# A change to a kernel

A Trainium2 kernel in raw Bass. Each change is traced through the code before it is run; then its result is given, and at the end why.

## The inputs

The reference program's inputs, by name, type and shape:

~~~text
x: float32 [4, 256, 128]
ctx_1024: float32 [4, 64, 128]
g_xattn: float32 [2]
g_ffn: float32 [2]
L0_xattn_Wq: float32 [128, 128]
L0_xattn_bq: float32 [128]
L0_xattn_Wk: float32 [128, 128]
L0_xattn_bk: float32 [128]
L0_xattn_Wv: float32 [128, 128]
L0_xattn_bv: float32 [128]
L0_ffn_router_w: float32 [8, 128]
L0_ffn_w1: float32 [8, 256, 128]
L0_ffn_w2: float32 [8, 128, 256]
L1_xattn_Wq: float32 [128, 128]
L1_xattn_bq: float32 [128]
L1_xattn_Wk: float32 [128, 128]
L1_xattn_bk: float32 [128]
L1_xattn_Wv: float32 [128, 128]
L1_xattn_bv: float32 [128]
L1_xattn_Wp: float32 [128, 128]
L1_xattn_bp: float32 [128]
L1_ffn_w_gate: float32 [384, 128]
L1_ffn_w_up: float32 [384, 128]
L1_ffn_w_down: float32 [128, 384]
~~~

## The kernel

This version passes the check below. Parts that the changes do not touch are left out, as marked.

~~~python
import numpy as np
D = 128
BATCH, SEQ, CTX = 4, 256, 64
TOKENS = BATCH * SEQ
HALVES = 2
HT = TOKENS // HALVES
TILES = HT // D
BPH = BATCH // HALVES
TPB = SEQ // D
EXPERTS = 8
FC = 2
HEADS, HD = 16, 8
INTER = 384
IC = INTER // D
QBLOCK = 32
NBLK = D // QBLOCK
LN_EPS = 1e-5
QMAX = 32767.0
WQMAX = 7.0
QMIN_SCALE = 1e-12
SIG_STEPS = 65536.0
ROUND = 1.5 * 2.0 ** 23
MAGIC = float(0x5F3759DF)
RS = 0.375 ** 0.5
PA = {"wq": 0, "wkT": 128, "wvT": 256, "ctxT": 384, "rwT": 640, "bq": 648, "bk": 649}
PA_COLS = 650
PB = {"wqT": 0, "wkT": 128, "wvT": 256, "wpT": 384}
PB_COLS = 512
ROW = {"bv0": 0, "bq1": 128, "bk1": 256, "bv1": 384, "bp1": 512, "g": 640}
ROW_COLS = 644
G_XATTN0, G_XATTN1, G_FFN0, G_FFN1 = 0, 1, 2, 3
def build(nc, x, packa, packb, rows, experts, lpbq, gates, out):
# ... lines 33 to 37 left out
    ACT = mybir.ActivationFunctionType
    ALU = mybir.AluOpType
    X = mybir.AxisListType.X
    ctx = ExitStack()
    with ctx:
        def sb(name, shape, dt=f32):
            return ctx.enter_context(nc.sbuf_tensor(name, shape, dt))
        def sem(name):
            return ctx.enter_context(nc.semaphore(name))
        bank = [ctx.enter_context(nc.psum_tensor(f"bank{i}", [128, 512], f32)) for i in range(8)]
# ... lines 48 to 57 left out
        def A(name, n):
            return pa[:, PA[name]:PA[name] + n]
        def B(name):
            return pb[:, PB[name]:PB[name] + D]
        def R(name, n=D):
            return row[0:1, ROW[name]:ROW[name] + n]
# ... lines 64 to 84 left out
        NUM, DEN = D, 2 * HEADS
# ... lines 86 to 104 left out
        NT = HALVES * TILES
# ... lines 106 to 116 left out
        NB = 4
# ... lines 118 to 122 left out
        def buffers(t, start, n):
            return [t[:, k * 512:(k + 1) * 512] for k in range(start, start + n)]
        h_hi, h_lo = buffers(high_parts, 0, NB), buffers(low_parts, 0, NB)
        w_hi, w_lo = buffers(we_hi, 0, EXPERTS), buffers(we_lo, 0, EXPERTS)
        def raw(e):
            return wexp[:, e * 512:(e + 1) * 512]
        ge, hm = buffers(hidden, 0, NB), buffers(hidden, NB, NB)
        yT = xT
        y0 = sb("y0", [128, TOKENS])
# ... lines 132 to 142 left out
        x4 = sb("x4", [128, 8, D])
# ... lines 144 to 152 left out
        wT_lo = sb("wT_lo", [128, 3 * IC, D], f32r)
        nx = sb("nx", [128, TOKENS], i16)
        gq = stream
        ng = sb("ng", [128, IC, TOKENS], i16)
        def third(t, dt=None):
            t = t if dt is None else t.bitcast(dt)
            return t.rearrange("p (c n) -> p c n", c=IC)
        wb_n = ng[:, :, :].rearrange("p c n -> p (c n)")[:, 0:3 * IC * D].rearrange("p (c k) -> p c k", k=QBLOCK)
        nu = third(wexp[:, 0:1536], i16)
        sq = third(wexp[:, 1536:3072], u16)
        sg = third(hidden[:, 0:3072])
        pg = sg
        n3 = ng
        og = gq
        n4 = nu
        o_hi = third(we_hi[:, 0:IC * TOKENS])
        o_lo = third(we_lo[:, 0:IC * TOKENS])
        res = hidden[:, 3072:4096]
        STG = ("x", "g", "u", "p", "o")
        amax = {k: sb(f"amax_{k}", [128, 6]) for k in STG}
        amax1 = {k: sb(f"amax1_{k}", [128, 1]) for k in STG}
        gmax = {k: sb(f"gmax_{k}", [128, 1]) for k in STG}
        scale = {k: sb(f"scale_{k}", [128, 1]) for k in STG}
        step_raw = {k: sb(f"step_raw_{k}", [128, 1]) for k in STG}
        mul = {k: sb(f"mul_{k}", [128, 1]) for k in STG}
        unit = {k: sb(f"unit_{k}", [128, 1]) for k in "po"}
        per_unit = {k: sb(f"per_unit_{k}", [128, 1]) for k in "po"}
        unit["g"] = unit["u"] = scale["x"]
        per_unit["g"] = per_unit["u"] = mul["x"]
        per_scale = {k: sb(f"per_scale_{k}", [128, 1]) for k in "gup"}
        floor = {k: sb(f"floor_{k}", [128, 1]) for k in "gpo"}
# ... lines 184 to 189 left out
        exp_in = [sem(f"exp_in{k}") for k in range(2)]
        pa_in, pb_in, row_in, lpbq_in, out_done = map(
            sem, ("pa_in", "pb_in", "row_in", "lpbq_in", "out_done"))
        const_ready, const_late, number_ready, pool_step = map(
            sem, ("const_ready", "const_late", "number_ready", "pool_step"))
        dve_step, zero_ready, ident_ready = map(sem, ("dve_step", "zero_ready", "ident_ready"))
# ... lines 196 to 211 left out
        rows_in = [sem(f"rows_in{k}") for k in range(4)]
        we_high, we_split, z_ready = map(sem, ("we_high", "we_split", "z_ready"))
        gelu_done, gated, hi_done, lo_done, y_done = map(
            sem, ("gelu_done", "gated", "hi_done", "lo_done", "y_done"))
        yT_ready, yN_mm, x3_ready = map(sem, ("yT_ready", "yN_mm", "x3_ready"))
        q_mm, q_sub, qe_ready, qeT_mm, qeT_ready, inv_ready, qn_ready = map(
            sem, ("q_mm", "q_sub", "qe_ready", "qeT_mm", "qeT_ready", "inv_ready", "qn_ready"))
        nd_mm, ao_ready, aoT_mm, aoT_ready, proj_mm, x4_ready = map(
            sem, ("nd_mm", "ao_ready", "aoT_mm", "aoT_ready", "proj_mm", "x4_ready"))
        x4T_mm, x4T_ready, wb_scale, wb_ready, wT_mm, wT_ready, wT_split = map(
            sem, ("x4T_mm", "x4T_ready", "wb_scale", "wb_ready", "wT_mm", "wT_ready", "wT_split"))
        amax_ready = {k: sem(f"amax_ready_{k}") for k in STG}
        gmax_ready = {k: sem(f"gmax_ready_{k}") for k in STG}
        mul_ready = {k: sem(f"mul_ready_{k}") for k in STG}
        xmax_mm, xmax_ready = map(sem, ("xmax_mm", "xmax_ready"))
        nx_ready, xq_ready, gu_mm, gu_ready, n3_ready = map(
            sem, ("nx_ready", "xq_ready", "gu_mm", "gu_ready", "n3_ready"))
        ng_ready, sg_ready, sq_ready, nu_ready, n4_ready, ohi_ready, olo_ready = map(
            sem, ("ng_ready", "sg_ready", "sq_ready", "nu_ready", "n4_ready", "ohi_ready", "olo_ready"))
        centre_ready, wqc_mm, wqc_ready, q_read = map(sem, ("centre_ready", "wqc_mm", "wqc_ready", "q_read"))
        bias_in = sem("bias_in")
        dn_mm, res_ready, nx_high, ohi_dve, scale_ready = map(
            sem, ("dn_mm", "res_ready", "nx_high", "ohi_dve", "scale_ready"))
        UNITS = EXPERTS * HALVES * FC
        FIRST = HALVES * FC
        LATE = 2
        GATED = LATE * FIRST
        NATIVE = (0, 1, 2, EXPERTS - 2, EXPERTS - 1)
        LAST = UNITS - 2 * FIRST
        ORDER = [0, 1, 4, 5, 2, 3] + list(range(6, LAST))
        ORDER += [LAST + e * FIRST + h * FC + c for h in range(HALVES) for e in range(2) for c in range(FC)]
        UNIT = [(u // FIRST, (u // FC) % HALVES, u % FC) for u in ORDER]
        RING = 4
        def split(e):
            return e not in NATIVE
        def split_count(p):
            return sum(split(UNIT[k][0]) for k in range(p + 1))
        def slot_user(p):
            return max((k for k in range(p % NB, p, NB) if split(UNIT[k][0])), default=None)
        def pair_of(p):
            return (p - GATED) // FC
        PAIRS = [UNIT[p][:2] for p in range(GATED, UNITS, FC)]
        def rows_at(k):
            return half(gate_rows[k % RING // HALVES], k % HALVES)
        DVE_TILES = {1: 2, 2: 4, 3: 2, 4: 2, 7: 2, 8: 2}
        def by_act(n):
            return sum(DVE_TILES[k] < TILES for k in DVE_TILES if k <= n)
        def norms_to(n):
            return sum(k <= n for k in DVE_TILES)
        def nd_bank(h, k):
            return bank[6 + h] if k == 0 else bank[h]
        def half(t, h):
            return t[:, h * HT:(h + 1) * HT]
        def tiles(t, h):
            return t[:, h * TILES:(h + 1) * TILES, :]
        def by_head(t):
            return t[:, :].rearrange("p (a c) -> p a c", c=HD)
        block = ctx.enter_context(nc.Block())
        @block.sync
        def _(sp):
# ... lines 272 to 280 left out
            at = ROW["bq1"]
            sp.dma_start(bq_rows[:, :], rows[0:1, at:at + D].broadcast_to([128, D])).then_inc(bias_in, 16)
            for h in range(HALVES):
                sp.wait_ge(gateT_ready[h], 1)
# ... lines 285 to 303 left out
        def _(pool):
            steps = [0]
            def step(ins):
                steps[0] += 1
                ins.then_inc(pool_step, 1)
                return steps[0]
            def link(ins):
                pool.wait_ge(pool_step, step(ins))
            def rstd_of(n):
                pool.wait_ge(var_ready, n)
                h = (n - 1) % HALVES
                pool.tensor_tensor(rstd[:, h, :], var[:, h, :], neg_half[:, :], ALU.pow).then_inc(rstd_ready, 1)
# ... lines 316 to 319 left out
            pool.iota(number[:, :], pattern=[[1, EXPERTS]], base=0, channel_multiplier=0,
                      allow_small_or_imprecise_dtypes=True).then_inc(number_ready, 1)
            pool.wait_ge(const_ready, 1)
            def low_weights(e):
                cols = slice(0, 512 if split(e) else 256)
                pool.wait_ge(we_high, e + 1)
                pool.tensor_tensor(w_lo[e][:, cols], raw(e)[:, cols], w_hi[e][:, cols].bitcast(f32), ALU.subtract)\
                    .then_inc(we_split, 1)
# ... lines 328 to 352 left out
            def low_columns(c):
                pool.wait_ge(wT_ready, c + 1)
                k = slice(IC * c, IC * c + IC)
                pool.tensor_tensor(wT_lo[:, k, :], wT[:, k, :], wT_hi[:, k, :].bitcast(f32), ALU.subtract)\
                    .then_inc(wT_split, 1)
# ... lines 358 to 381 left out
            for k in STG[1:]:
                pool.wait_ge(amax_ready[k], 1)
                pool.partition_all_reduce(gmax[k][:, :], amax1[k][:, :], 128, bass.bass_isa.ReduceOp.absmax)\
                    .then_inc(gmax_ready[k], 1)
        @block.scalar
        def _(act):
            def evac(dst, src, ready, n, done):
                act.wait_ge(ready, n)
                act.activation(dst, src, ACT.Copy).then_inc(done, 1)
            def normalise(src, n):
                h = (n - 1) % HALVES
                if n > 2:
                    act.wait_ge(xT_mm, n - 2)
                act.wait_ge(shift_ready, norms_to(n))
                for t in range(DVE_TILES[n], TILES):
                    last = act.activation(xn[:, h * TILES + t, :], src[:, h * TILES + t, :], ACT.Identity,
                                          bias=shift[:, h, t:t + 1], scale=rstd[:, h, t:t + 1])
                last.then_inc(xn_act, 1)
            def high_weights(e):
                cols = slice(0, 512 if split(e) else 256)
                act.wait_ge(exp_in[2 * e // EXPERTS], 16)
                act.activation(w_hi[e][:, cols], raw(e)[:, cols], ACT.Copy).then_inc(we_high, 1)
# ... lines 404 to 413 left out
            def exp_scores(h):
                act.wait_ge(s_sub, h + 1)
                act.activation(sc[:, h, :, :], sc[:, h, :, :], ACT.Exp).then_inc(pr_ready, 1)
            def prob_columns(h):
                evac(prT[:, h, :, :].rearrange("p t d -> p (t d)"), bank[3][:, (1 - h) * 256:(2 - h) * 256],
                     prT_mm, h + 1, prT_ready)
# ... lines 420 to 434 left out
            def gelu(p):
                act.wait_ge(z_ready, p + 1)
                if NB <= p < GATED + NB:
                    act.wait_ge(y_done, p - NB + 1)
                elif p >= GATED + NB:
                    act.wait_ge(gated, p - NB - GATED + 1)
                act.activation(ge[p % NB][:, :], bank[4 + p % NB][:, :], ACT.Gelu).then_inc(gelu_done, 1)
            def high(p):
                act.wait_ge(gated, p - GATED + 1)
                if slot_user(p) is not None:
                    act.wait_ge(y_done, slot_user(p) + 1)
                act.activation(h_hi[p % NB][:, :], hm[p % NB][:, :], ACT.Copy).then_inc(hi_done, 1)
            def gate_tanh(h):
                act.wait_ge(dm_ready, h + 1)
                act.activation(ex_[:, h, :], g2_[:, h, :], ACT.Tanh, scale=0.5).then_inc(ex_ready, 1)
            def gate_columns(h):
                act.wait_ge(gateT_mm, h + 1)
                act.activation(half(gateT, h), bank[2 + h][0:EXPERTS, :], ACT.Copy).then_inc(gateT_ready[h], 1)
            def first_expert(h):
                evac(half(y0, h), bank[h][:, :], y_done, ORDER.index(FC * h + FC - 1) + 1, y0_ready)
            def weight_columns(c):
                act.wait_ge(wT_mm, c + 1)
                src = bank[c % 2][:, 0:IC * D].rearrange("p (c d) -> p c d", d=D)
                k = slice(IC * c, IC * c + IC)
                act.activation(wT_hi[:, k, :], src, ACT.Copy)
                act.activation(wT[:, k, :], src, ACT.Copy).then_inc(wT_ready, 1)
# ... lines 461 to 503 left out
            for h in range(HALVES):
                evac(aoT[h], bank[4 + h][:, :], aoT_mm, h + 1, aoT_ready)
            act.activation(table_load[:, 0:1], row[0:1, 0:1], ACT.Sigmoid)
            for h in range(HALVES):
                normalise(x4, 7 + h)
            for h in range(HALVES):
                evac(half(x4T, h), bank[4 + h][:, :], x4T_mm, h + 1, x4T_ready)
            act.wait_ge(mul_ready["x"], 1)
            for h in range(HALVES):
                act.wait_ge(xT_mm, 7 + h)
                act.activation(half(nx, h), bank[6 + h][:, :], ACT.Copy, scale=mul["x"][:, :]).then_inc(xq_ready, 1)
            for n in range(IC * HALVES):
                act.wait_ge(gu_mm, n + 1)
                act.activation(half(gq[:, n // HALVES, :], n % HALVES), bank[n][:, :], ACT.Copy)\
                    .then_inc(gu_ready, 1)
            act.wait_ge(mul_ready["g"], 1)
            for c in range(IC):
                act.activation(ng[:, c, :], gq[:, c, :], ACT.Copy, scale=mul["g"][:, :]).then_inc(ng_ready, 1)
                act.wait_ge(ng_ready, c + 1)
                act.wait_ge(scale_ready, 1)
                act.activation(sg[:, c, :], ng[:, c, :], ACT.Sigmoid, scale=scale["g"][:, :])\
                    .then_inc(sg_ready, 1)
                if c > 0:
                    act.wait_ge(sg_ready, c + 1)
                    act.activation(sq[:, c, :], sg[:, c, :], ACT.Copy, scale=SIG_STEPS).then_inc(sq_ready, 1)
            act.wait_ge(mul_ready["u"], 1)
            for n in range(IC * HALVES):
                act.activation(half(nu[:, n // HALVES, :], n % HALVES), bank[n][:, :], ACT.Copy,
                               scale=mul["u"][:, :]).then_inc(nu_ready, 1)
            act.wait_ge(mul_ready["p"], 1)
            for c in range(1, IC):
                act.activation(n3[:, c, :], pg[:, c, :], ACT.Copy, scale=mul["p"][:, :]).then_inc(n3_ready, 1)
            act.wait_ge(mul_ready["o"], 1)
            for n in range(1, IC * HALVES):
                c, h = n // HALVES, n % HALVES
                act.activation(half(n4[:, c, :], h), half(og[:, c, :], h), ACT.Copy, scale=mul["o"][:, :])\
                    .then_inc(n4_ready, 1)
                if h == 1:
# ... lines 542 to 544 left out
        def _(dve):
            steps = [0]
            def step(ins):
                steps[0] += 1
                ins.then_inc(dve_step, 1)
                return steps[0]
            def link(ins):
                dve.wait_ge(dve_step, step(ins))
            dve.memset(zero16[:, :], 0.0).then_inc(zero_ready, 1)
            step(dve.memset(ident[:, :], 0.0))
# ... lines 555 to 560 left out
            dve.wait_ge(ident_ready, 4)
            dve.tensor_scalar(centre[:, :], ident[:, :], -1.0 / D, None, ALU.add).then_inc(centre_ready, 1)
            def statistics(src, h):
                for t in range(TILES):
                    m = step(dve.bn_stats(stats[:, h, t, :], src[:, h * TILES + t, :]))
                dve.wait_ge(dve_step, m)
                for t in range(TILES):
                    m = step(dve.bn_aggr(mv[:, h, t, :], stats[:, h, t, :]))
                dve.wait_ge(dve_step, m)
                dve.tensor_scalar(var[:, h, :], mv[:, h, :, 1], LN_EPS, None, ALU.add).then_inc(var_ready, 1)
            def rstd_of(n):
                h = (n - 1) % HALVES
# ... lines 573 to 588 left out
            def normalise(src, n):
                h = (n - 1) % HALVES
                dve.wait_ge(rstd_ready, n)
                dve.scalar_tensor_tensor(out=shift[:, h, :], in0=mv[:, h, :, 0], scalar=-1.0,
                                         in1=rstd[:, h, :], op0=ALU.mult, op1=ALU.mult).then_inc(shift_ready, 1)
                if n > 2:
                    dve.wait_ge(xT_mm, n - 2)
                for t in range(DVE_TILES[n]):
                    last = dve.tensor_scalar(xn[:, h * TILES + t, :], src[:, h * TILES + t, :],
                                             mv[:, h, t, 0:1], rstd[:, h, t:t + 1], ALU.subtract, ALU.mult)
                last.then_inc(xn_ready, 1)
            def blocks(t):
                return t[:, :, :].rearrange("p c (b k) -> p (c b) k", k=QBLOCK)
            def over_block(t):
                return t[:, :].unsqueeze(2).broadcast_to([128, 3 * IC * NBLK, QBLOCK])
            def weight_scales():
                dve.wait_ge(lpbq_in, 16)
                link(dve.tensor_reduce(wb_max[:, :], wq4[:, :, :].rearrange("p c (b k) -> p (c b) k", k=QBLOCK),
                                       X, ALU.max, apply_absolute_value=True))
                link(dve.tensor_scalar(wb_s[:, :], wb_max[:, :], 1.0 / WQMAX, QMIN_SCALE, ALU.mult, ALU.max))
                step(dve.reciprocal(wb_r[:, :], wb_s[:, :]))
            def weight_rounds():
                dve.wait_ge(dve_step, steps[0])
                dve.tensor_tensor(wb_n[:, :, :], blocks(wq4), over_block(wb_r), ALU.mult).then_inc(wb_scale, 1)
            def weight_values():
                dve.wait_ge(wb_scale, 1)
                dve.tensor_tensor(blocks(wb_i), wb_n[:, :, :], over_block(wb_s), ALU.mult).then_inc(wb_ready, 1)
            def scores(h):
                s = bank[h][:, 0:TILES * CTX].rearrange("p (t c) -> p t c", c=CTX)
                dve.wait_ge(s_mm, h + 1)
                link(dve.tensor_reduce(smax[:, h, :], s, X, ALU.max))
                dve.tensor_tensor(sc[:, h, :, :], s, smax[:, h, :].unsqueeze(2).broadcast_to([128, TILES, CTX]),
                                  ALU.subtract).then_inc(s_sub, 1)
            def probability_sums(h):
                dve.wait_ge(pr_ready, h + 1)
                link(dve.tensor_reduce(ssum[:, h, :], sc[:, h, :, :], X, ALU.add))
                link(dve.reciprocal(smax[:, h, :], ssum[:, h, :]))
                link(dve.tensor_scalar(ssum[:, h, :], smax[:, h, :], tg[:, G_XATTN0:G_XATTN0 + 1], None, ALU.mult))
            def add_attention(h):
                dve.wait_ge(pv_mm, h + 1)
                for t in range(TILES):
                    b, k = t // TPB, t % TPB
                    slot = k * BPH + b
                    last = dve.scalar_tensor_tensor(out=x2[:, h * TILES + t, :],
                                                    in0=bank[4 + 2 * h + b][:, k * D:(k + 1) * D],
                                                    scalar=ssum[:, h, slot:slot + 1],
                                                    in1=xin[:, h * TILES + t, :], op0=ALU.mult, op1=ALU.add)
                last.then_inc(pv_read, 1)
                dve.wait_ge(pv_read, h + 1)
            def low_tokens(h):
                dve.wait_ge(xhi_ready, h + 1)
                dve.tensor_tensor(half(xlo, h), bank[h][:, :], half(xhi, h).bitcast(f32), ALU.subtract)\
                    .then_inc(xlo_ready, 1)
            def router_tiles(h):
                return (tiles(t, h) for t in (lg_, best_, place_, top1_, top2_, gate_))
            wide_gates = [128, TILES, EXPERTS]
            def over(t):
                return t.broadcast_to(wide_gates)
            def top_values(h):
                lg, best, place, top1, top2, gate = router_tiles(h)
                dve.wait_ge(lg_mm, h + 1)
                dve.tensor_copy(lg, bank[2 + h][:, 0:TILES * EXPERTS].rearrange("p (t e) -> p t e", e=EXPERTS))\
                    .then_inc(lg_read, 1)
                dve.wait_ge(lg_read, h + 1)
                for t in range(TILES):
                    n = step(dve.max(best[:, t, :], lg[:, t, :]))
                dve.wait_ge(dve_step, n)
                dve.tensor_tensor(g2_[:, h, :], best[:, :, 1], best[:, :, 0], ALU.subtract).then_inc(dm_ready, 1)
            def top_places(h):
                lg, best, place, top1, top2, gate = router_tiles(h)
                order = number[:, :].unsqueeze(1).broadcast_to(wide_gates)
                dve.wait_ge(number_ready, 1)
                for t in range(TILES):
                    n = step(dve.max_index(place[:, t, :], best[:, t, :], lg[:, t, :]))
                dve.wait_ge(dve_step, n)
                step(dve.tensor_tensor(top1, order, over(place[:, :, 0:1]), ALU.is_equal))
                return step(dve.tensor_tensor(top2, order, over(place[:, :, 1:2]), ALU.is_equal))
            def gates_of(h, n):
                lg, best, place, top1, top2, gate = router_tiles(h)
                g1, g2, th = mr_[:, h, :], g1_[:, h, :], ex_[:, h, :]
                dve.wait_ge(ex_ready, h + 1)
                step(dve.tensor_scalar(g1, th, -0.5, 0.5, ALU.mult, ALU.add))
                m = step(dve.tensor_scalar(g2, th, 0.5, 0.5, ALU.mult, ALU.add))
                dve.wait_ge(dve_step, n)
                dve.wait_ge(dve_step, m - 1)
                step(dve.tensor_tensor(top1, top1, over(g1.unsqueeze(2)), ALU.mult))
                dve.wait_ge(dve_step, m)
                link(dve.tensor_tensor(top2, top2, over(g2.unsqueeze(2)), ALU.mult))
                dve.tensor_tensor(gate, top1, top2, ALU.add).then_inc(gate_ready, 1)
            def keys_by_head(t):
                return t[:, :, :].rearrange("p b (a c) -> p (b a) c", c=HD)
            kwide = [128, HALVES * HEADS, HD]
            def keys_less_max():
                dve.wait_ge(k1_ready, 1)
                link(dve.tensor_reduce(k1max[:, :], keys_by_head(k1), X, ALU.max))
                dve.tensor_tensor(keys_by_head(k1), keys_by_head(k1),
                                  k1max[:, :].unsqueeze(2).broadcast_to(kwide), ALU.subtract).then_inc(k1_soft, 1)
            def keys_sum():
                dve.wait_ge(k1_soft, 2)
                step(dve.tensor_reduce(k1sum[:, :], keys_by_head(k1e), X, ALU.add))
            def keys_softmax(n):
                dve.wait_ge(dve_step, n)
                link(dve.reciprocal(k1max[:, :], k1sum[:, :]))
                dve.tensor_tensor(keys_by_head(k1), keys_by_head(k1e),
                                  k1max[:, :].unsqueeze(2).broadcast_to(kwide), ALU.mult).then_inc(k1_soft, 1)
# ... lines 694 to 727 left out
            def gate_unit(p):
                k = pair_of(p)
                dve.wait_ge(gelu_done, p + 1)
                if UNIT[p][2] == 0:
                    dve.wait_ge(rows_in[k % RING], 16 * (k // RING + 1))
                if p >= GATED + NB:
                    if split(UNIT[p - NB][0]):
                        dve.wait_ge(hi_done, split_count(p - NB))
                    else:
                        dve.wait_ge(y_done, p - NB + 1)
                dve.tensor_tensor(hm[p % NB][:, :], ge[p % NB][:, :], rows_at(k), ALU.mult).then_inc(gated, 1)
            def low(p):
                dve.wait_ge(hi_done, split_count(p))
                if slot_user(p) is not None:
                    dve.wait_ge(y_done, slot_user(p) + 1)
                dve.tensor_tensor(h_lo[p % NB][:, :], hm[p % NB][:, :], h_hi[p % NB][:, :].bitcast(f32),
                                  ALU.subtract).then_inc(lo_done, 1)
            def late_gate(k, h):
                dve.wait_ge(late_in[k], 16)
                if k == 0:
                    dve.wait_ge(y0_ready, h + 1)
                    dve.tensor_tensor(half(y0, h), half(y0, h), half(late_rows[0], h), ALU.mult).then_inc(late_gated, 1)
                else:
                    dve.wait_ge(y_done, GATED)
                    dve.tensor_tensor(half(y1, h), bank[h][:, :], half(late_rows[1], h), ALU.mult)\
                        .then_inc(late_gated, 1)
            def late_sum(h):
                dve.wait_ge(late_gated, LATE * HALVES)
                dve.tensor_tensor(half(y0, h), half(y0, h), half(y1, h), ALU.add).then_inc(late_gated, 1)
            def experts_sum(h):
                dve.wait_ge(y_done, UNITS - 2 * FC * (HALVES - 1 - h))
                dve.wait_ge(late_gated, LATE * HALVES + h + 1)
                dve.tensor_tensor(half(yT, h), bank[2 + h][:, :], half(y0, h), ALU.add).then_inc(yT_ready, 1)
            gate_unit(GATED)
            for p in range(GATED, UNITS):
# ... lines 763 to 776 left out
            def add_experts(h):
                dve.wait_ge(yN_mm, h + 1)
                dve.scalar_tensor_tensor(out=tiles(x3, h).rearrange("p t d -> p (t d)"), in0=bank[4 + h][:, :],
                                         scalar=tg[:, G_FFN0:G_FFN0 + 1],
                                         in1=tiles(x2, h).rearrange("p t d -> p (t d)"),
                                         op0=ALU.mult, op1=ALU.add).then_inc(x3_ready, 1)
                dve.wait_ge(x3_ready, h + 1)
            wide = [128, TILES * HEADS, HD]
            def q_values(h):
                dve.wait_ge(bias_in, 16)
                dve.wait_ge(rstd_ready, 5 + h)
                dve.wait_ge(q_mm, h + 1)
                for t in range(TILES):
                    k = slice(t * D, (t + 1) * D)
                    n = dve.scalar_tensor_tensor(out=qe[h][:, k], in0=bank[h][:, k], scalar=rstd[:, h, t:t + 1],
                                                 in1=bq_rows[:, :], op0=ALU.mult, op1=ALU.add)
                n.then_inc(q_read, 1)
            def q_less_max(h):
                dve.wait_ge(q_read, h + 1)
                link(dve.tensor_reduce(qmax[h][:, :], by_head(qe[h]), X, ALU.max))
                dve.tensor_tensor(by_head(qe[h]), by_head(qe[h]), qmax[h][:, :].unsqueeze(2).broadcast_to(wide),
                                  ALU.subtract).then_inc(q_sub, 1)
            def nd(h, k):
                return nd_bank(h, k)[:, 0:TPB * (NUM + DEN)].rearrange("p (t c) -> p t c", c=NUM + DEN)
            def sums_inverted(h):
                for k in range(BPH):
                    dve.wait_ge(nd_mm, h * BPH + k + 1)
                    dve.reciprocal(inv[h][:, k * TPB:(k + 1) * TPB, :, :].rearrange("p t k a -> p t (k a)"),
                                   nd(h, k)[:, :, NUM:]).then_inc(inv_ready, 1)
            def attention(h):
                for t in range(TILES):
                    k = t // TPB
                    dve.wait_ge(inv_ready, h * BPH + k + 1)
                    n = step(dve.tensor_tensor(by_head(ao[h])[:, t * HEADS:(t + 1) * HEADS, :],
                                               nd(h, k)[:, t % TPB, 0:NUM].rearrange("p (a c) -> p a c", c=HD),
                                               inv[h][:, t, 0, :].unsqueeze(2).broadcast_to([128, HEADS, HD]),
                                               ALU.mult))
                return n
            def add_q(h, n):
                dve.wait_ge(dve_step, n)
                dve.wait_ge(qn_ready, h + 1)
                dve.tensor_tensor(ao[h], ao[h], qn[h][:, :], ALU.add).then_inc(ao_ready, 1)
            def add_linear_attention(h):
                dve.wait_ge(proj_mm, h + 1)
                dve.scalar_tensor_tensor(out=tiles(x4, h).rearrange("p t d -> p (t d)"), in0=bank[2 + h][:, :],
                                         scalar=tg[:, G_XATTN1:G_XATTN1 + 1],
                                         in1=tiles(x3, h).rearrange("p t d -> p (t d)"),
                                         op0=ALU.mult, op1=ALU.add).then_inc(x4_ready, 1)
                dve.wait_ge(x4_ready, h + 1)
            add_experts(0)
            statistics(x3, 0)
            experts_sum(1)
            add_experts(1)
            statistics(x3, 1)
            for h in range(HALVES):
                q_values(h)
                q_less_max(h)
            sums_inverted(0)
            add_q(0, attention(0))
            sums_inverted(1)
            add_q(1, attention(1))
            add_linear_attention(0)
            statistics(x4, 0)
            add_linear_attention(1)
            normalise(x4, 7)
            def tokens_max(column, t):
                step(dve.tensor_reduce(amax["x"][:, column:column + 1], t.rearrange("p t d -> p (t d)"),
                                       X, ALU.max, apply_absolute_value=True))
            statistics(x4, 1)
            dve.wait_ge(xn_ready, norms_to(7))
            dve.wait_ge(xn_act, by_act(7))
            tokens_max(0, tiles(xn, 0))
            normalise(x4, 8)
            dve.wait_ge(xn_ready, norms_to(8))
            tokens_max(1, tiles(xn, 1)[:, 0:TILES // 2, :])
            dve.wait_ge(xn_act, by_act(8))
            tokens_max(2, tiles(xn, 1)[:, TILES // 2:, :])
            def max_over(k, n):
                dve.wait_ge(dve_step, steps[0])
                dve.tensor_reduce(amax1[k][:, :], amax[k][:, 0:n], X, ALU.max).then_inc(amax_ready[k], 1)
            def multiplier(k):
                dve.wait_ge(gmax_ready[k], 1)
                link(dve.tensor_scalar(step_raw[k][:, :], gmax[k][:, :], 1.0 / QMAX, floor[k][:, :],
                                       ALU.mult, ALU.max))
                dve.reciprocal(mul[k][:, :], step_raw[k][:, :]).then_inc(mul_ready[k], 1)
            def product_of(out, a, b, n, c=None):
                dve.wait_ge(dve_step, n)
                return step(dve.tensor_scalar(out[:, :], a[:, :], b[:, :], c, ALU.mult,
                                              *(() if c is None else (ALU.mult,))))
            def scaled(out, a, b, n):
                dve.wait_ge(dve_step, n)
                return step(dve.tensor_scalar(out[:, :], a[:, :], b, None, ALU.mult))
            def product_max(k, n):
                if k == "g":
                    dve.wait_ge(gu_ready, n + 1)
                    unit_ = half(gq[:, n // HALVES, :], n % HALVES)
                else:
                    dve.wait_ge(gu_mm, IC * HALVES + n + 1)
                    unit_ = bank[n][:, :]
                step(dve.tensor_reduce(amax[k][:, n:n + 1], unit_, X, ALU.max, apply_absolute_value=True))
            def chunk_max(k, t, c, n):
                dve.wait_ge(dve_step, n)
                step(dve.tensor_reduce(amax[k][:, c:c + 1], t[:, c, :], X, ALU.max, apply_absolute_value=True))
            max_over("x", 3)
            dve.wait_ge(xmax_mm, 1)
            dve.tensor_reduce(xmax[:, :], bank[3][0:1, 0:128], X, ALU.max).then_inc(xmax_ready, 1)
            dve.wait_ge(gmax_ready["x"], 1)
            link(dve.tensor_scalar(scale["x"][:, :], bank[3][:, 256:257], 1.0 / QMAX, QMIN_SCALE, ALU.mult, ALU.max))
            dve.reciprocal(mul["x"][:, :], scale["x"][:, :]).then_inc(mul_ready["x"], 1)
            dve.wait_ge(mul_ready["x"], 1)
            n = scaled(floor["g"], mul["x"], QMIN_SCALE, steps[0])
            for h in range(HALVES):
                dve.wait_ge(xq_ready, h + 1)
                dve.tensor_copy(half(xhi, h), half(nx, h)).then_inc(nx_high, 1)
                dve.wait_ge(nx_high, h + 1)
                dve.tensor_tensor(half(xlo, h), half(nx, h), half(xhi, h).bitcast(f32), ALU.subtract)\
                    .then_inc(nx_ready, 1)
            for n in range(IC * HALVES):
                product_max("g", n)
            max_over("g", IC * HALVES)
            multiplier("g")
            dve.tensor_tensor(scale["g"][:, :], step_raw["g"][:, :], unit["g"][:, :], ALU.mult).then_inc(scale_ready, 1)
            def sigmoid_steps(c):
                dve.wait_ge(sg_ready, c + 1)
                return step(dve.tensor_scalar(sq[:, c, :], sg[:, c, :], SIG_STEPS, None, ALU.mult))
            def gate_product(c, n):
                if n:
                    dve.wait_ge(dve_step, n)
                return step(dve.tensor_tensor(pg[:, c, :], ng[:, c, :], sq[:, c, :], ALU.mult))
            product_max("u", 0)
            dve.wait_ge(scale_ready, 1)
            dve.wait_ge(mul_ready["g"], 1)
            n = scaled(unit["p"], scale["g"], 1.0 / SIG_STEPS, steps[0])
            n = product_of(per_scale["g"], mul["g"], per_unit["g"], n - 1)
            product_max("u", 1)
# ... lines 912 to 920 left out
            dve.wait_ge(sq_ready, 1)
            m = gate_product(1, None)
            max_over("u", IC * HALVES)
            chunk_max("p", pg, 1, m)
            dve.wait_ge(sq_ready, 2)
            m = gate_product(2, None)
            multiplier("u")
            chunk_max("p", pg, 2, m)
            max_over("p", IC)
            n = product_of(scale["u"], step_raw["u"], unit["u"], m)
            dve.wait_ge(mul_ready["u"], 1)
            product_of(per_scale["u"], mul["u"], per_unit["u"], m)
            multiplier("p")
            dve.wait_ge(mul_ready["p"], 1)
            last = [step(dve.tensor_scalar(n3[:, 0, :], pg[:, 0, :], mul["p"][:, :], None, ALU.mult))]
            n = product_of(scale["p"], step_raw["p"], unit["p"], steps[0] - 1)
            m = product_of(per_scale["p"], mul["p"], per_unit["p"], steps[0] - 2)
            dve.wait_ge(nu_ready, HALVES)
            dve.wait_ge(dve_step, last[0])
            def gated_up(c):
                return step(dve.tensor_tensor(og[:, c, :], n3[:, c, :], nu[:, c, :], ALU.mult))
            last = [gated_up(0)]
            n = product_of(unit["o"], scale["p"], scale["u"], n)
            m = product_of(per_unit["o"], per_scale["p"], per_scale["u"], m)
            for c in range(1, IC):
                dve.wait_ge(n3_ready, c)
                dve.wait_ge(nu_ready, HALVES * (c + 1))
                last.append(gated_up(c))
                if c == 1:
                    scaled(floor["o"], per_unit["o"], QMIN_SCALE, m)
                chunk_max("o", og, c - 1, last[c - 1])
            chunk_max("o", og, IC - 1, last[IC - 1])
            max_over("o", IC)
            multiplier("o")
            dve.tensor_scalar(tscale[:, :], step_raw["o"][:, :], unit["o"][:, :], tg[:, G_FFN1:G_FFN1 + 1],
                              ALU.mult, ALU.mult)
            dve.wait_ge(mul_ready["o"], 1)
            for n in range(IC * HALVES):
                c, h = n // HALVES, n % HALVES
                whole, hi = half(n4[:, c, :], h), half(o_hi[:, c, :], h)
                if n == 0:
                    link(dve.tensor_scalar(whole, half(og[:, c, :], h), mul["o"][:, :], None, ALU.mult))
                else:
                    dve.wait_ge(n4_ready, n)
                if h == 0:
                    dve.tensor_copy(hi, whole).then_inc(ohi_dve, 1)
                    dve.wait_ge(ohi_dve, c + 1)
                else:
                    dve.wait_ge(ohi_ready, c + 1)
                dve.tensor_tensor(half(o_lo[:, c, :], h), whole, hi.bitcast(f32), ALU.subtract)\
# ... lines 971 to 977 left out
        def _(pe):
            mm = pe.matmul
            def keep_warm(b, n):
                for _ in range(n):
                    mm(bank[b][:, 0:256], zero16[:, 0:128], zero16[:, 0:256], start=True, stop=True)
            WARM_XN = {7: (1, 4), 8: (1, 20)}
            def transposes(dst, src, h, which=range(TILES)):
                for t in which:
                    last = pe.transpose(dst[:, t * 128:(t + 1) * 128], src[:, h * TILES + t, :], ident[:, :])
                return last
            def normalised(dst, n):
                if n in WARM_XN:
                    keep_warm(*WARM_XN[n])
                h = (n - 1) % HALVES
                pe.wait_ge(xn_ready, norms_to(n))
                last = transposes(dst, xn, h, range(DVE_TILES[n]))
                if DVE_TILES[n] < TILES:
                    pe.wait_ge(xn_act, by_act(n))
                    last = transposes(dst, xn, h, range(DVE_TILES[n], TILES))
                last.then_inc(xT_mm, 1)
            def three(dst, whi, wlo, xh, xl, start, stop, low_ready=None):
                mm(dst, whi, xh, start=start, stop=False)
                mm(dst, wlo, xh, start=False, stop=False)
                if low_ready:
                    pe.wait_ge(*low_ready)
                return mm(dst, whi, xl, start=False, stop=stop)
            def bias_rows(dst, k):
                for part in (row_hi, row_lo):
                    mm(dst[:, :], ones_r[:, :], part[:, k, :].unsqueeze(1).broadcast_to([1, TILES, D]),
                       start=(part is row_hi), stop=False)
            def context_rows(dst, w, bias):
                mm(dst, ones[0:1, 0:128], bias.unsqueeze(1).broadcast_to([1, HALVES, D]), start=True, stop=False)
                for h in range(HALVES):
                    last = mm(dst[:, h * D:(h + 1) * D], A("ctxT", 256)[:, h * 128:(h + 1) * 128], w,
                              start=False, stop=(h == HALVES - 1))
                return last
            def score_bias(h):
                b = slice(h * BPH * CTX, (h + 1) * BPH * CTX)
                mm(bank[h][:, 0:TILES * CTX], A("bq", 1).broadcast_to([128, 128]),
                   kT[:, b].unsqueeze(1).broadcast_to([128, TPB, BPH * CTX]), start=True, stop=False)
            def score_products(h):
                s = bank[h][:, 0:TILES * CTX]
                pe.wait_ge(xT_ready, h + 1)
                for t in range(TILES):
                    b = h * BPH + t // TPB
                    slot = (t % TPB) * BPH + t // TPB
                    last = mm(s[:, slot * CTX:(slot + 1) * CTX], half(xT, h)[:, t * D:(t + 1) * D],
                              wqk[:, b * CTX:(b + 1) * CTX], start=False, stop=(t == TILES - 1))
                last.then_inc(s_mm, 1)
            def prob_columns(h):
                pe.wait_ge(pr_ready, h + 1)
                for k in range(TPB):
                    at = (1 - h) * 256 + k * D
                    last = pe.transpose(bank[3][:, at:at + D],
                                        sc[:, h, k * BPH:(k + 1) * BPH, :].rearrange("p b c -> p (b c)"),
                                        ident[:, :])
                last.then_inc(prT_mm, 1)
            def attend(h):
                pe.wait_ge(prT_ready, h + 1)
                for k in range(TPB):
                    for b in range(BPH):
                        rows_ = slice(b * CTX, (b + 1) * CTX)
                        last = mm(bank[4 + 2 * h + b][:, k * D:(k + 1) * D], prT[rows_, h, k, :], v0[rows_, h, :],
                                  start=True, stop=True)
                last.then_inc(pv_mm, 1)
            pe.wait_ge(zero_ready, 1)
            keep_warm(7, 19)
            pe.wait_ge(pa_in, 16)
            mm(bank[0][:, 0:256], A("wkT", D), A("ctxT", 256), start=True, stop=True).then_inc(kT_mm, 1)
            keep_warm(7, 5)
            pe.wait_ge(kT_ready, 1)
            mm(bank[5][:, 0:256], A("wq", D), kT[:, :], start=True, stop=True).then_inc(wqk_mm, 1)
            keep_warm(7, 6)
            pe.wait_ge(ident_ready, 4)
            normalised(bank[6], 1)
            pe.wait_ge(const_ready, 1)
            pe.wait_ge(row_in, 16)
            mm(bank[2][:, 0:4], ones[0:1, 0:128], R("g", 4), start=True, stop=True).then_inc(g_mm, 1)
            score_bias(0)
            keep_warm(7, 2)
# ... lines 1058 to 1076 left out
            def z_passes(p, which):
# ... lines 1078 to 1080 left out
                for n in which:
# ... lines 1082 to 1089 left out
                    else:
                        pe.wait_ge(xlo_ready, h + 1)
                        mm(out_, w_hi[e][:, k], half(xlo, h), start=False, stop=True).then_inc(z_ready, 1)
            def z_unit(p):
                z_passes(p, (0, 1, 2))
            def logits(h, beside):
                pe.wait_ge(xlo_ready, h + 1)
                for t in range(TILES):
                    k = slice(h * HT + t * D, h * HT + (t + 1) * D)
                    at = t * EXPERTS
                    last = three(bank[2 + h][:, at:at + EXPERTS], xhi[:, k], xlo[:, k], rw_hi[:, :], rw_lo[:, :],
                                 True, True)
                    if t < TILES - 1:
                        z_passes(beside[t // 2], (0, 1) if t % 2 == 0 else (2,))
                last.then_inc(lg_mm, 1)
                z_passes(beside[1], (2,))
            def first_pair(p):
                for k in (p, p + 1):
                    z_passes(k, (0, 1))
                for k in (p, p + 1):
                    z_passes(k, (2,))
            def y_first(p):
                e, h, c = UNIT[p]
                k = slice(256 + c * D, 256 + (c + 1) * D)
                pe.wait_ge(gelu_done, p + 1)
                if e > 0 and c == 0:
                    pe.wait_ge(y0_ready, h + 1)
                mm(bank[h][:, :], raw(e)[:, k], ge[p % NB][:, :], start=c == 0, stop=c == FC - 1).then_inc(y_done, 1)
# ... lines 1118 to 1131 left out
            def weight_columns(c):
                pe.wait_ge(wb_ready, 1)
                pe.wait_ge(late_gated, HALVES)
                if c >= 2:
                    pe.wait_ge(wT_ready, c - 1)
                if c == 1:
                    pe.wait_ge(wqc_ready, 1)
                for k in range(IC):
                    last = pe.transpose(bank[c % 2][:, k * D:(k + 1) * D], wb_i[:, IC * c + k, :], ident[:, :])
                last.then_inc(wT_mm, 1)
            def experts_to_tokens(h):
                pe.wait_ge(yT_ready, h + 1)
                for t in range(TILES):
                    last = pe.transpose(bank[4 + h][:, t * D:(t + 1) * D], half(yT, h)[:, t * D:(t + 1) * D],
                                        ident[:, :])
                last.then_inc(yN_mm, 1)
            def gate_columns(h):
                pe.wait_ge(lg_read, h + 1)
                pe.wait_ge(gate_ready, h + 1)
                for t in range(TILES):
                    last = pe.transpose(bank[2 + h][0:EXPERTS, t * D:(t + 1) * D], gate_[:, h * TILES + t, :],
                                        ident[:, :])
                last.then_inc(gateT_mm, 1)
# ... lines 1155 to 1177 left out
            for p in range(GATED, UNITS):
# ... lines 1179 to 1183 left out
                if p == 16:
                    pe.wait_ge(centre_ready, 1)
                    pe.wait_ge(late_gated, HALVES)
                    mm(bank[1][:, 0:D], centre[:, :], B("wqT"), start=True, stop=True).then_inc(wqc_mm, 1)
                if p in (17, 19, 21):
                    weight_columns((p - 17) // 2)
            def key_products(k):
                pe.wait_ge(k1_soft, 3)
                pe.wait_ge(yT_ready, k + 1)
                rows_ = slice(k * CTX, (k + 1) * CTX)
                for h in range(HALVES):
                    last = mm(bank[2 + k][:, h * (D + 1):(h + 1) * (D + 1)], k1[rows_, h, :], v1[rows_, h, :],
                              start=True, stop=True)
                last.then_inc(kv_mm, 1)
# ... lines 1198 to 1203 left out
            key_products(1)
            pe.wait_ge(x3_ready, HALVES)
            transposes(bank[7], x3, 1).then_inc(xT_mm, 1)
            for h in range(HALVES):
                pe.wait_ge(xT_ready, 3 + h)
                for t in range(TILES):
                    last = mm(bank[h][:, t * D:(t + 1) * D], half(xT, h)[:, t * D:(t + 1) * D], wqc[:, :],
                              start=True, stop=True)
                last.then_inc(q_mm, 1)
            pe.wait_ge(kv_raw_ready, BPH)
            for k in range(HALVES):
                bias_rows(bank[2 + k], 1)
            keep_warm(5, 4)
            for h in range(HALVES):
                pe.wait_ge(qe_ready, h + 1)
                for t in range(TILES):
                    last = pe.transpose(bank[4 + h][:, t * D:(t + 1) * D], qe[h][:, t * D:(t + 1) * D], ident[:, :])
                last.then_inc(qeT_mm, 1)
                keep_warm(5 if h == 0 else 7, 3)
                pe.wait_ge(kv_ready, 1)
                pe.wait_ge(qeT_ready, h + 1)
                for t in range(TILES):
                    at = (t % TPB) * (NUM + DEN)
                    last = mm(nd_bank(h, t // TPB)[:, at:at + NUM + DEN], qeT[h][:, t * D:(t + 1) * D],
                              kv[:, h * BPH + t // TPB, :], start=True, stop=True)
                    if t % TPB == TPB - 1:
                        last.then_inc(nd_mm, 1)
            for h in range(HALVES):
                keep_warm(5, 2 * h)
                pe.wait_ge(ao_ready, h + 1)
                for t in range(TILES):
                    last = pe.transpose(bank[4 + h][:, t * D:(t + 1) * D], ao[h][:, t * D:(t + 1) * D], ident[:, :])
                last.then_inc(aoT_mm, 1)
                keep_warm(5 - h, 3)
                pe.wait_ge(aoT_ready, h + 1)
                for t in range(TILES):
                    last = mm(bank[2 + h][:, t * D:(t + 1) * D], aoT[h][:, t * D:(t + 1) * D], B("wpT"),
                              start=False, stop=(t == TILES - 1))
                last.then_inc(proj_mm, 1)
            for h in range(HALVES):
                keep_warm(1, 3)
                pe.wait_ge(x4_ready, h + 1)
                transposes(bank[4 + h], x4, h).then_inc(x4T_mm, 1)
            for h in range(HALVES):
                normalised(bank[6 + h], 7 + h)
            keep_warm(1, 12)
            pe.wait_ge(amax_ready["x"], 1)
            pe.transpose(bank[3][0:1, 0:128], amax1["x"][:, 0:1], ident[:, :]).then_inc(xmax_mm, 1)
            keep_warm(1, 2)
            pe.wait_ge(xmax_ready, 1)
            mm(bank[3][:, 256:260], ones[0:1, 0:128], xmax[:, :].broadcast_to([1, 4]), start=True, stop=True)\
                .then_inc(gmax_ready["x"], 1)
            keep_warm(1, 12)
            pe.wait_ge(wT_split, IC)
            pe.wait_ge(x4T_ready, HALVES)
            for n in range(2 * IC * HALVES):
                c, h = n // HALVES, n % HALVES
                w = c + IC if c < IC else c - IC
                if n < HALVES:
                    pe.wait_ge(nx_high, h + 1)
                if n >= IC * HALVES:
                    pe.wait_ge(gu_ready, n - IC * HALVES + 1)
                three(bank[n % (IC * HALVES)][:, :], wT_hi[:, w, :], wT_lo[:, w, :], half(xhi, h), half(xlo, h),
                      True, True, (nx_ready, h + 1)).then_inc(gu_mm, 1)
            pe.wait_ge(n3_ready, IC - 1)
            keep_warm(6, 24)
            pe.wait_ge(amax_ready["o"], 1)
            keep_warm(6, 20)
            for n in range(IC * HALVES):
# ... lines 1273 to 1279 left out
def kernel(**inputs):
# ... lines 1281 to 1284 left out
    def chunks(w):
        return w.reshape(-1, D, w.shape[1]).transpose(1, 0, 2)
# ... lines 1287 to 1301 left out
    args = [nc.dram_tensor(k, v.shape, _mybir.dt.from_np(v.dtype), kind="ExternalInput").ap()
            for k, v in arrays.items()]
    out = nc.dram_tensor("out", (D, TOKENS), _mybir.dt.float32, kind="ExternalOutput").ap()
    gates = nc.dram_tensor("gates", (EXPERTS, TOKENS), _mybir.dt.float32).ap()
# ... lines 1306 to 1309 left out
~~~

## The check

Each version is built for the chip and then run in the instruction-level simulator with its race detector on. The run must end, and the outputs must be finite and agree with the reference within bounds. A version can fail by a data race, a semaphore race, a deadlock, NaN or inf, wrong values, a read of memory that it has not written, or a refusal by the build. The simulator fills memory that was never written with NaN and refuses most reads of bytes that still belong to an earlier tile.

## Change 1, to the kernel above

~~~diff
--- before.py
+++ after.py
@@ -168,6 +168,7 @@
         o_hi = third(we_hi[:, 0:IC * TOKENS])
         o_lo = third(we_lo[:, 0:IC * TOKENS])
         res = hidden[:, 3072:4096]
+        sizes = y0[:, 0:TOKENS // 2].bitcast(mybir.dt.bfloat16)
         STG = ("x", "g", "u", "p", "o")
         amax = {k: sb(f"amax_{k}", [128, 6]) for k in STG}
         amax1 = {k: sb(f"amax1_{k}", [128, 1]) for k in STG}
@@ -229,7 +230,7 @@
         ng_ready, sg_ready, sq_ready, nu_ready, n4_ready, ohi_ready, olo_ready = map(
             sem, ("ng_ready", "sg_ready", "sq_ready", "nu_ready", "n4_ready", "ohi_ready", "olo_ready"))
         centre_ready, wqc_mm, wqc_ready, q_read = map(sem, ("centre_ready", "wqc_mm", "wqc_ready", "q_read"))
-        bias_in = sem("bias_in")
+        bias_in, g_read = map(sem, ("bias_in", "g_read"))
         dn_mm, res_ready, nx_high, ohi_dve, scale_ready = map(
             sem, ("dn_mm", "res_ready", "nx_high", "ohi_dve", "scale_ready"))
         UNITS = EXPERTS * HALVES * FC
@@ -513,11 +514,12 @@
                 act.wait_ge(xT_mm, 7 + h)
                 act.activation(half(nx, h), bank[6 + h][:, :], ACT.Copy, scale=mul["x"][:, :]).then_inc(xq_ready, 1)
             for n in range(IC * HALVES):
-                act.wait_ge(gu_mm, n + 1)
+                act.wait_ge(g_read, n + 1)
                 act.activation(half(gq[:, n // HALVES, :], n % HALVES), bank[n][:, :], ACT.Copy)\
                     .then_inc(gu_ready, 1)
             act.wait_ge(mul_ready["g"], 1)
             for c in range(IC):
+                act.wait_ge(gu_ready, HALVES * (c + 1))
                 act.activation(ng[:, c, :], gq[:, c, :], ACT.Copy, scale=mul["g"][:, :]).then_inc(ng_ready, 1)
                 act.wait_ge(ng_ready, c + 1)
                 act.wait_ge(scale_ready, 1)
@@ -867,16 +869,19 @@
                 dve.wait_ge(dve_step, n)
                 return step(dve.tensor_scalar(out[:, :], a[:, :], b, None, ALU.mult))
             def product_max(k, n):
+                dve.wait_ge(gu_mm, (IC * HALVES if k == "u" else 0) + n + 1)
+                largest = dve.tensor_reduce(amax[k][:, n:n + 1], bank[n][:, :], X, ALU.max, apply_absolute_value=True)
                 if k == "g":
-                    dve.wait_ge(gu_ready, n + 1)
-                    unit_ = half(gq[:, n // HALVES, :], n % HALVES)
+                    largest.then_inc(g_read, 1)
                 else:
-                    dve.wait_ge(gu_mm, IC * HALVES + n + 1)
-                    unit_ = bank[n][:, :]
-                step(dve.tensor_reduce(amax[k][:, n:n + 1], unit_, X, ALU.max, apply_absolute_value=True))
+                    step(largest)
             def chunk_max(k, t, c, n):
                 dve.wait_ge(dve_step, n)
                 step(dve.tensor_reduce(amax[k][:, c:c + 1], t[:, c, :], X, ALU.max, apply_absolute_value=True))
+            def chunk_min(k, t, c, n):
+                dve.wait_ge(dve_step, n)
+                step(dve.tensor_scalar(sizes[:, :], t[:, c, :], 0.0, None, ALU.min, ALU.min,
+                                       accum_out=amax[k][:, IC + c:IC + c + 1]))
             max_over("x", 3)
             dve.wait_ge(xmax_mm, 1)
             dve.tensor_reduce(xmax[:, :], bank[3][0:1, 0:128], X, ALU.max).then_inc(xmax_ready, 1)
@@ -893,6 +898,7 @@
                     .then_inc(nx_ready, 1)
             for n in range(IC * HALVES):
                 product_max("g", n)
+            dve.wait_ge(g_read, IC * HALVES)
             max_over("g", IC * HALVES)
             multiplier("g")
             dve.tensor_tensor(scale["g"][:, :], step_raw["g"][:, :], unit["g"][:, :], ALU.mult).then_inc(scale_ready, 1)
@@ -938,7 +944,8 @@
             dve.wait_ge(nu_ready, HALVES)
             dve.wait_ge(dve_step, last[0])
             def gated_up(c):
-                return step(dve.tensor_tensor(og[:, c, :], n3[:, c, :], nu[:, c, :], ALU.mult))
+                return step(dve.tensor_tensor_reduce(og[:, c, :], n3[:, c, :], nu[:, c, :], 1.0, 0.0, ALU.mult, ALU.max,
+                                                     amax["o"][:, c:c + 1]))
             last = [gated_up(0)]
             n = product_of(unit["o"], scale["p"], scale["u"], n)
             m = product_of(per_unit["o"], per_scale["p"], per_scale["u"], m)
@@ -948,9 +955,11 @@
                 last.append(gated_up(c))
                 if c == 1:
                     scaled(floor["o"], per_unit["o"], QMIN_SCALE, m)
-                chunk_max("o", og, c - 1, last[c - 1])
-            chunk_max("o", og, IC - 1, last[IC - 1])
-            max_over("o", IC)
+                chunk_min("o", og, c - 1, last[c - 1])
+            chunk_min("o", og, IC - 1, last[IC - 1])
+            dve.wait_ge(dve_step, steps[0])
+            dve.tensor_reduce(amax1["o"][:, :], amax["o"][:, 0:2 * IC], X, ALU.max, apply_absolute_value=True)\
+                .then_inc(amax_ready["o"], 1)
             multiplier("o")
             dve.tensor_scalar(tscale[:, :], step_raw["o"][:, :], unit["o"][:, :], tg[:, G_FFN1:G_FFN1 + 1],
                               ALU.mult, ALU.mult)
~~~

### Trace

1. The diff, hunk by hunk.
 - `sizes` is a new bf16 view of `y0[:, 0:512]`, 1024 elements per partition, with no new storage.
 - `g_read` is a new semaphore beside `bias_in`.
 - ACT's evacuation of banks 0..5 into `gq` waits on `g_read` instead of `gu_mm`, and `gu_ready` waits are added before the `ng` activations.
 - `product_max("g", n)` now reads `bank[n]`, waits on `gu_mm`, and increments `g_read` instead of `dve_step`. `chunk_min` is new.
 - `g_read >= 6` is waited for before `max_over("g", 6)`.
 - `gated_up` becomes `tensor_tensor_reduce` with an accumulator in `amax["o"][:, c]`.
 - `chunk_max("o", ...)` becomes `chunk_min` into columns 3..5, and the last reduce covers six columns with absolute value.

2. Can PE, DVE and ACT meet in one bank during the g phase? At n=0 PE's `three(...)` increments `gu_mm` to 1. DVE waits `gu_mm >= 0+0+1`, reads bank 0 and makes `g_read` 1. ACT waits `g_read >= 1`, reads bank 0 and makes `gu_ready` 1. At n=3 the values are 4, 4, 4, and at n=5 they are 6, 6, 6. While DVE reads bank n, ACT can be only in a lower bank and PE in a higher one, or in a reused bank already released. The Trainium skill's PSUM page reports an error for two engines in one bank and quadrant, reads against reads included. The old form kept DVE out of the banks here; the new one orders it before ACT.

3. Can PE's second round overwrite a bank too early? For n=6, PE waits `gu_ready >= 6-6+1 = 1` before writing bank 0, and for n=11 it waits for 6. `gu_ready = n+1` follows ACT's read, which follows `g_read = n+1`, which completes DVE's read. Both readers are covered. The u calls wait `gu_mm >= 7` for bank 0 and 12 for bank 5, as before.

4. Does the cycle PE, DVE, ACT block? The first six products need no `gu_ready`. `g_read` increments need only `gu_mm` and earlier DVE work. Before that loop DVE waits for `xq_ready`, which ACT issues before its evacuation loop. ACT asks for `mul_ready["g"]` only after issuing all six evacuations. The multiplier needs all six `g_read` values and Pool's reduction, neither of which needs `ng`. No cycle forms.

5. `g_read` has one incrementing engine and is never cleared. Its waits are 1..6 on ACT and 6 on DVE, so different increments cannot meet a value ambiguously.

6. Which ordering went with the removed `gu_ready` wait on DVE? Formerly `mul_ready["g"]` implied that `gq` was complete. Now ACT could read `gq` on its own queue right after its own write. The added `act.wait_ge(gu_ready, HALVES * (c + 1))` gives 2, 4, 6 for c=0,1,2, exactly the two halves of each chunk. ACT's read-after-write is therefore semaphore ordered.

7. DVE later overwrites `gq` as `og`. ACT's writes to chunk c finish before `ng_ready = c+1`, because of step 6's wait, and `sg_ready` or `sq_ready` follows `ng_ready`. DVE waits `sq_ready >= 2`, which ACT issues for c=2, before the u multiplier, well before `gated_up(0)`. Every ACT access to `gq` is ordered before the new writer.

8. The g maxima no longer advance `steps[0]`. `max_over("g", 6)` waits `dve_step` at the current step, which is the one for `scaled(floor["g"], ...)`. That still covers `floor["g"]` before `multiplier("g")`. The six columns themselves are covered by `dve.wait_ge(g_read, IC * HALVES)`. After `product_max("u", 0)`, `n - 1` in `product_of(per_scale["g"], ...)` names that u step, and its operands are separately covered by `mul_ready` waits. The counting holds.

9. Are the values of the g maximum unchanged? `gq` was a Copy of the same bank, so reading the fp32 bank directly gives the same maximum, up to any rounding in `stream`, whose declaration is left out. The effect on the scale would be slight.

10. Is anything live in `y0` when `sizes` is written? The last printed readers are DVE's `late_sum` and `experts_sum`. `experts_sum(1)` increments `yT_ready`; PE waits for it, transposes and increments `yN_mm`, and `add_experts(1)` waits `yN_mm >= 2`. ACT's `first_expert` writes are ordered through `y0_ready`. The printed code has no later reader. Size: 512 fp32 columns are 2048 bytes, equal to 1024 bf16, matching `t[:, c, :]`.

11. The DVE order at the end is `gated_up(0)`, `gated_up(1)`, floor, `chunk_min(0)`, `gated_up(2)`, `chunk_min(1)`, `chunk_min(2)`. `chunk_min(0)` waits `last[0]`, `chunk_min(1)` waits `last[1]` and `chunk_min(2)` waits `last[2]`, so each read of `og` is covered. All three write `sizes`, and `chunk_min(2)` does not wait for `chunk_min(1)`. Is this write-after-write a race? Nobody reads `sizes`, and both writers are on one strict-FIFO engine whose next op, by the Trainium skill's VectorE page, does not start until the pipe empties unless it is not held. That page warns only about reads after writes. Write-after-write under the detector is not stated, so a small risk stays.

12. Accumulators: `amax["o"]` is `[128, 6]`. Columns 0..2 get max(0, products) and columns 3..5 get min(0, values), since `IC + c` is 3, 4, 5. The final absolute max over 0:6 equals the largest magnitude. All six are written before the read, and `dve.wait_ge(dve_step, steps[0])` names the step of `chunk_min(2)`, covering the earlier ones and `floor["o"]`. `amax_ready["o"]` rises once, as Pool and PE expect.

13. Operand legality: `tensor_tensor_reduce` takes two i16 SBUF inputs (`n3`, `nu`) and an fp32 accumulator, with scale 1.0 and start 0.0, which leaves the product intact. `chunk_min` has one SBUF source and a bf16 SBUF destination that is discarded; the accumulator destination is fp32. VectorE computes in fp32, so the minimum should not be rounded by that output. If it were, the scale would move by about 2^-9 and only extreme values might clip. Operands start at partition 0, so no quadrant mismatch arises.

14. No fault was found. The riskiest new accesses are the DVE bank reads placed before ACT's, closed by `act.wait_ge(g_read, n + 1)`, and the `gq` read on ACT, closed by the `gu_ready` wait. What remains is the unwaited rewrite of `sizes` and the builder's view of the accumulator forms. The forecast is a pass.

Verdict before the run: it passes the check (chance of passing: 77 in 100).

### Result

The version failed with a data race.

~~~text
RaceCondition: Single-core race (core 0)
WRITE(y0) without proper synchronization with prior op WRITE(y0) which is DVE instruction #316, but this WRITE is only synchronized with DVE instructions through #314.
Prior Instruction I-1092 : DVE TensorScalarPtr wait:S[dve_step]>=166 out=[dt.bfloat16@y0_set:[[2048, 128], [1, 1024]], dt.float32@amax_o_set+3:[[6, 128], [1, 1]]] in=[dt.float32@stream_set:[[3072, 128], [1, 1024]], 0] op0=AluOpType.min reverse0=False op1=AluOpType.min reverse1=False apply_transpose=False is_tensor_scalar_addr=False is_scalar_tensor_tensor=False is_tensor_tensor_scan=False negate_second_output=False  update:S[dve_step]++1
Current Instruction I-1097 : DVE TensorScalarPtr wait:S[dve_step]>=169 out=[dt.bfloat16@y0_set:[[2048, 128], [1, 1024]], dt.float32@amax_o_set+4:[[6, 128], [1, 1]]] in=[dt.float32@stream_set+1024:[[3072, 128], [1, 1024]], 0] op0=AluOpType.min reverse0=False op1=AluOpType.min reverse1=False apply_transpose=False is_tensor_scalar_addr=False is_scalar_tensor_tensor=False is_tensor_tensor_scan=False negate_second_output=False  update:S[dve_step]++1
~~~

## Trying a fix

Step 11 names it: `chunk_min(1)` (I-1097) rewrites `sizes` in `y0` after waiting only for `last[1]`, step 169. `chunk_min(0)` (I-1092) is DVE #316, step 171. `chunk_min(2)` repeats the slip. Each rewrite must wait for the preceding one; `steps[0]` supplies that.

~~~diff
--- before.py
+++ after.py
@@ -880,5 +880,5 @@
                 step(dve.tensor_reduce(amax[k][:, c:c + 1], t[:, c, :], X, ALU.max, apply_absolute_value=True))
             def chunk_min(k, t, c, n):
-                dve.wait_ge(dve_step, n)
+                dve.wait_ge(dve_step, max(n, steps[0]))
                 step(dve.tensor_scalar(sizes[:, :], t[:, c, :], 0.0, None, ALU.min, ALU.min,
                                        accum_out=amax[k][:, IC + c:IC + c + 1]))
~~~

The three waits become 170, 172 and 173, while the `chunk_min` calls are steps 171, 173 and 174. Each rewrite of `sizes` now follows the previous one, and `og` stays covered. Every awaited increment is issued earlier on DVE, so no deadlock arises and no count moves. What remains is values: the first run stopped before they were compared, and the accumulator's start or rounding through bf16 could still disturb the `o` scale. A pass is likely. Chance of passing: 88 in 100.

The patched version passed the check.

The run confirms that the waits of 170, 172 and 173 satisfy the detector and that the values stay within bounds; the patched version was not run on a chip. The fault is cured with more order than needed: chunk 0 also waits for `gated_up(1)` and `floor["o"]`, chunk 1 for `gated_up(2)`. Waiting for the previous `chunk_min` step beside `n` would suffice. "Step 11 names it" is too generous: that step names only `chunk_min(2)` after `chunk_min(1)`.

## Why change 1 failed

The rule comes from the message: two such DVE writes of the same bytes need synchronization that covers the first (a wait or an explicit drain), even in program order. It is not shown for every engine: PE's `keep_warm` rewrites the same columns of a bank with no wait between its matmuls, and the kernel that has it passes. Before the change `chunk_max` read `og` and wrote only separate columns.

On a chip only the checker objects, by the printed code: no printed line reads `sizes` or later `y0`, and the accumulator columns are distinct and waited for through `steps[0]`. The Trainium skill measures stale reads on VectorE, not two writes, so their order in `y0` is not settled, but no printed result depends on it. Not run.

The trace in hindsight. Step 11 reached the right place and closed it wrongly. It wrote "`chunk_min(2)` does not wait for `chunk_min(1)`", then treated strict FIFO order and the pipe emptying as near enough to an ordering, leaving "a small risk". The Trainium skill says that the DRAIN is a start-to-start gap and not a visibility fence. The kernel's habit of a `dve_step` wait before dependent DVE work pointed the same way.

The step also missed the earlier pair, chunk 0 against chunk 1, which the message names. Its list of DVE instructions left out the two `product_of` calls, and it gave no count to set against the waits. Its own pair was unordered too, by one step, though the run stopped before reporting it. The patched version orders both pairs.

Step 9's possible rounding does not exist: the message prints `stream_set` as float32, so the Copy keeps the values. Step 14's "No fault was found" follows from step 11's closing.

To carry over. When VectorE instructions write the same bytes more than once, as when several discard their main output into one shared scratch to keep an accumulator, count the semaphore value that each waits for against the value that the previous write completes with. Program order on the engine did not satisfy this race detector, even for bytes that nobody reads.
